# A change to a kernel

A Trainium2 kernel in raw Bass. Each change is traced through the code before it is run; then its result is given, and at the end why.

## The inputs

From the reference program:

~~~python
kernel_name = 'mk_flamingo_gated_d1_seqx_r8_52c833'
~~~

The reference program's inputs, by name, type and shape:

~~~text
x: float32 [64, 64, 256]
ctx_512: float32 [64, 64, 64]
g_xattn: float32 [1]
g_ffn: float32 [1]
L0_xattn_Wq: float32 [256, 256]
L0_xattn_Wkv_expand: float32 [512, 64]
L0_xattn_Wout: float32 [256, 256]
L0_ffn_W_up: float32 [1024, 256]
L0_ffn_b_up: float32 [1024]
L0_ffn_W_down: float32 [128, 1024]
L0_ffn_b_down: float32 [128]
L0_ffn_W_q: float32 [1024, 128]
L0_ffn_keys: float32 [8, 45, 2, 64]
L0_ffn_down_embed: float32 [2048, 128]
L0_ffn_up_embed: float32 [2048, 256]
~~~

## The kernel

This version passes the check below. Parts that the changes do not touch are left out, as marked.

~~~python
import concourse.bass as bass
from concourse import mybir
from contextlib import ExitStack
TOKENS, DM, CTX = 4096, 256, 64
SEQ, HEADS, HD = 64, 16, 16
DUP, DP = 1024, 128
RH, NK, K8 = 8, 45, 8
SLOTS = RH * K8
NE, R = 2048, 128
C = NE // R
TILE = 128
TILES = TOKENS // TILE
Q = TILE // 2
EPS = 1e-5
MASKED = -1e30
def flamingo_layer(nc, x, ctx_512, g_xattn, g_ffn, Wq, Wkv, Wout, W_up, b_up, W_down, b_down, W_r,
                   keys, down_embed, up_embed, out):
    F, H, U = mybir.dt.float32, mybir.dt.bfloat16, mybir.dt.uint32
    ALU, ACT, AX = mybir.AluOpType, mybir.ActivationFunctionType, mybir.AxisListType
    x_d = x.rearrange("b s d -> (b s) d").rearrange("(t p) d -> t p d", p=TILE)
    ctx_d = ctx_512.rearrange("b s d -> (b s) d").rearrange("(t p) d -> t p d", p=TILE)
    out_d = out.rearrange("b s d -> (b s) d").rearrange("(t p) d -> t p d", p=TILE)
    rows_d = nc.dram_tensor("expert_rows", (2, Q, 2, SLOTS), H, kind="Internal").ap()
    es = ExitStack()
    with es:
        def sb(name, shape, dt=F):
            return es.enter_context(nc.sbuf_tensor(name, shape, dt))
        def sem(name):
            return es.enter_context(nc.semaphore(name))
        ident = sb("ident", [128, 128])
        ident_h = sb("ident_h", [128, 128], H)
        causal = sb("causal", [128, 8, SEQ], H)
        head_of = sb("head_of", [128, 8])
        col_iota = sb("col_iota", [128, C], H)
        a_iota = sb("a_iota", [128, K8, 2 * SLOTS], H)
        p_iota = sb("p_iota", [128, 1])
        minus_half = sb("minus_half", [128, 1])
        gates = sb("gates", [128, 2])
        bup_sb = sb("bup_sb", [128, DUP // 128])
# ... lines 40 to 57 left out
        rstdb = sb("rstdb", [128, 1])
        xn1 = sb("xn1", [128, DM])
        xn = sb("xn", [128, DM])
        xnT = sb("xnT", [128, 2, TILE])
        ctxT = sb("ctxT", [CTX, 2, 2, SEQ])
        qT = sb("qT", [128, 2, TILE])
        k_diag = sb("k_diag", [128, 2, 2, 8, SEQ])
        v_diag = sb("v_diag", [128, 2, 8, 2, HD + 1])
        smax = sb("smax", [128, HEADS])
        P = sb("P", [128, HEADS, SEQ])
        PT = sb("PT", [128, 8, TILE])
        rsum = sb("rsum", [128, 8, 2, 1])
        oT = sb("oT", [128, 2, TILE])
        x1 = sb("x1", [128, 2, DM])
        xn2T = sb("xn2T", [128, 2, TILE])
        up_pre = P[:, :, :].rearrange("p h k -> p (h k)").rearrange("p (a t) -> p a t", a=8)
        up_t = PT
        up_act = PT
        hT = sb("hT", [DP, TILE])
        sims = sb("sims", [128, 2, 2 * RH, NK])
        z = sb("z", [R, 2, TILE, C])
        zl = sb("zl", [R, 2, TILE, C])
        zll = sb("zll", [R, 2, TILE, C], H)
        x1k = sb("x1k", [128, 2, DM])
        top = sb("top", [128, 2 * RH, K8])
# ... lines 83 to 114 left out
        banks = [es.enter_context(nc.psum_tensor(f"bank{i}", [128, 512], F)) for i in range(8)]
        bT, bD, bG0, bG1, bS0, bS1, bP0, bP1 = banks
        bG, bS, bP = (bG0, bG1), (bS0, bS1), (bP0, bP1)
        wq_n = P[:, 0:8, :].rearrange("p h k -> p (h k)").rearrange("p (a k) -> p a k", a=2)
        wo_n = P[:, 8:16, :].rearrange("p h k -> p (h k)").rearrange("p (a k) -> p a k", a=2)
        wkv_n = PT[:, 0:2, :].rearrange("p a b -> p (a b)").rearrange("p (a k) -> p a k", a=4)
        z_flat = [z[:, n, :, :].rearrange("p t c -> p (t c)") for n in range(2)]
        zl_flat = [zl[:, n, :, :].rearrange("p t c -> p (t c)") for n in range(2)]
# ... lines 123 to 126 left out
        de_n = zl_flat[0].rearrange("p (c d) -> p c d", c=C)
        keysT = z_flat[1][:, 1024:2048].rearrange("p (h n) -> p h n", h=8)[:, :, 0:NK]
        S = {n: sem(n) for n in (
            "wq_in wkvo_in wup_in wdn_in router_in de_in ue_in small_in "
            "const_step ident_ok consts gate_done wT_pe wT_dve wT_act simw_pe simw_done "
            "x_in0 x_in1 ctx_in0 ctx_in1 stats stats2 eps_ok rstd_ok xn_ok xT_pe xT_sb ctxT_sb q_pe v_pe q_sb v_sb0 v_sb1 "
            "kdiag s_pe0 s_pe1 max0 max1 exp0 exp1 pt_pe0 pt_pe1 pt_sb0 pt_sb1 av_pe rs_ok o_ok "
            "oT_pe oT_sb wo_pe x1_ok lstats lstats2 leps_ok lrstd_ok xn2_ok x2T_pe x2T_sb "
            "up_pe0 up_pe1 pre0 pre1 tanh0 tanh1 act0 act1 hid_pe hid_sb sim_pe0 sim_pe1 sim_sb0 sim_sb1 "
            "z_pe0 z_pe1 z_pe2 z_pe3 z_sb0 z_sb1 z_sb2 z_sb3 "
            "zl_ok zll_ok x1k_ok top_v top_i rep_ok sums_ok best_v best_i b_ok ab_ok eq_ok pick_ok tree4 tree2 xy_ok "
            "e_ok rci_ok rh_ok rdup_ok dif_ok ex_ok exs_ok exr_ok p_ok sm_pe sm_ok rows_out "
            "rows_in0 rows_in1 hotrT0 hotrT1 hotr_in0 hotr_in1 hotc g_pe0 g_pe1 g_pe2 g_pe3 gm0 gm1 gm2 gm3 zs0 zs1 zs2 zs3 zp_ok zt_ok u_ok uh1 uh2 uh3 ul_ok "
            "uc0 uc1 uc2 w_pe0 w_pe1 w_pe2 w_pe3 w_sb0 w_sb1 w_sb2 w_sb3 out_pe y_ok y_out0 y_out1 settled"
        ).split()}
        class Tile:
            def __init__(self, eng, t, count, pair):
                self.eng, self.t, self.pair, self.count = eng, t, pair, count
                self.later = not isinstance(t, int)
            def wait(self, name):
                self.eng.wait_ge(S[name], self.count(1))
            def wait_apart(self, name):
                self.wait(name)
                self.eng.sem_inc(S["settled"], 1)
            def wait_dma(self, name, n=1):
                self.eng.wait_ge(S[name], 16 * n * self.count(1))
            def wait_dma_side(self, name):
                self.eng.wait_ge(S[name], 16 * (self.pair + 1))
            def free(self, name, n=1):
                if self.later or self.t > 0:
                    self.eng.wait_ge(S[name], n * self.count(0))
            def free_apart(self, name, n=1):
                if self.later or self.t > 0:
                    self.eng.wait_ge(S[name], n * self.count(0))
                    self.eng.sem_inc(S["settled"], 1)
            def free2(self, name, apart=False):
                if self.later or self.t > 1:
                    self.eng.wait_ge(S[name], self.count(-1))
                    if apart:
                        self.eng.sem_inc(S["settled"], 1)
            def free_dma_side(self, name):
                if self.later or self.pair > 0:
                    self.eng.wait_ge(S[name], 16 * self.pair)
        DEPTH = 5
        def one_turn(eng, turn, i):
            tiles = [Tile(eng, i - d, lambda k, t=i - d: t + k, (i - d) // 2) if 0 <= i - d < TILES else None
                     for d in range(DEPTH)]
            turn(*tiles, (i - 1) % 2)
        def start(eng, turn, i):
            one_turn(eng, turn, i)
        def pipeline(eng, turn):
            def at(i):
                one_turn(eng, turn, i)
# ... lines 180 to 189 left out
        def top_half(ap):
            return ap.bitcast(H)[:, :, 1::2]
# ... lines 192 to 209 left out
        ATTENTION, OTHERS = range(0, 3), range(3, len(list(weight_groups())))
# ... lines 211 to 225 left out
        def _(sp):
            def turn(L, A, Fw, B, Ct, side):
# ... lines 228 to 239 left out
                if B:
                    B.wait_apart("rh_ok")
                    for half in range(2):
                        sp.dma_start(rows_d[side, :, half, :], r_h[half * Q:half * Q + Q, :]).then_inc(S["rows_out"], 16)
                    B.wait_dma("rows_out", 2)
                    sp.sem_inc(S["settled"], 1)
# ... lines 246 to 259 left out
            sp.dma_start(wkv_n, Wkv.rearrange("(a p) k -> p a k", p=128)).then_inc(S["wkvo_in"], 16)
            sp.dma_start(bup_sb[:, :], b_up.rearrange("(a p) -> p a", p=128), allow_slow_non_contiguous=True).then_inc(S["small_in"], 16)
            sp.dma_start(bdn_sb[:, :], b_down.rearrange("(p a) -> p a", a=1)).then_inc(S["small_in"], 16)
            sp.dma_start(gates[:, 0:1], g_xattn.rearrange("(a b) -> a b", b=1).to_broadcast([128, 1])).then_inc(S["small_in"], 16)
# ... lines 264 to 279 left out
        def _(pool):
            def turn(L, A, Fw, B, Ct, side):
                if B:
                    B.wait("z_sb3")
                    B.free2("g_pe3")
                    if Ct:
                        Ct.wait("uc2")
                    nc.gpsimd.tensor_tensor(zl[:, side, :, :], z[:, side, :, :], top_half(z[:, side, :, :]), ALU.subtract).then_inc(S["zl_ok"], 1)
                if B:
                    B.wait("zl_ok")
                    nc.gpsimd.tensor_tensor(zll[:, side, :, :], zl[:, side, :, :], top_half(zl[:, side, :, :]), ALU.subtract).then_inc(S["zll_ok"], 1)
                if A:
                    A.wait("leps_ok")
                    nc.gpsimd.tensor_tensor(rstdb[:, :], vepsb[:, :], minus_half[:, :], ALU.pow).then_inc(S["lrstd_ok"], 1)
                if L:
                    L.wait("eps_ok")
                    nc.gpsimd.tensor_tensor(rstd[:, :], veps[:, :], minus_half[:, :], ALU.pow).then_inc(S["rstd_ok"], 1)
            steps = [0]
            def step(ins):
                ins.then_inc(S["const_step"], 1)
                steps[0] += 1
                pool.wait_ge(S["const_step"], steps[0])
            small = dict(allow_small_or_imprecise_dtypes=True)
            step(nc.gpsimd.memset(ident[:, :], 0.0))
            step(nc.gpsimd.memset(minus_half[:, :], -0.5))
            nc.gpsimd.affine_select(out=ident[:, :], in_=ident[:, :], compare_op=ALU.not_equal, fill=1.0,
                                    base=0, pattern=[[-1, 128]], channel_multiplier=1).then_inc(S["ident_ok"], 1)
            start(pool, turn, 0)
            step(nc.gpsimd.memset(causal[:, :, :], 0.0))
            step(nc.gpsimd.memset(head_of[:, :], 1.0))
            step(nc.gpsimd.memset(v_diag[:, :, :, :, :], 0.0))
            for s in range(2):
                rows = causal[s * SEQ:s * SEQ + SEQ, :, :]
                step(nc.gpsimd.affine_select(out=rows, in_=rows, compare_op=ALU.is_ge, fill=MASKED,
                                             base=0, pattern=[[0, 8], [-1, SEQ]], channel_multiplier=1))
            for odd in range(2):
                step(nc.gpsimd.memset(v_diag[odd * 64:odd * 64 + 64, :, :, odd, HD:HD + 1], 1.0))
            step(nc.gpsimd.affine_select(out=head_of[:, :], in_=head_of[:, :], compare_op=ALU.is_ge, fill=0.0,
                                         base=0, pattern=[[-HD, 8]], channel_multiplier=1))
            step(nc.gpsimd.affine_select(out=head_of[:, :], in_=head_of[:, :], compare_op=ALU.is_ge, fill=0.0,
                                         base=HD - 1, pattern=[[HD, 8]], channel_multiplier=-1))
            pool.wait_ge(S["ident_ok"], 1)
            nc.gpsimd.tensor_copy(ident_h[:, :], ident[:, :]).then_inc(S["consts"], 1)
            start(pool, turn, 1)
            step(nc.gpsimd.memset(uc[:, :, :, :], 0.0))
            step(nc.gpsimd.iota(col_iota[:, :], pattern=[[1, C]], base=0, channel_multiplier=0, **small))
            step(nc.gpsimd.iota(a_iota[:, :, :], pattern=[[1, K8], [0, 2 * SLOTS]], base=0, channel_multiplier=0, **small))
            nc.gpsimd.iota(p_iota[:, :], pattern=[[0, 1]], base=0, channel_multiplier=1, **small).then_inc(S["consts"], 1)
            pool.wait_ge(S["simw_done"], 1)
            pipeline(pool, turn)
        @block.scalar
        def _(act):
            def turn(L, A, Fw, B, Ct, side):
                def copy(dst, src, done, scale=1.0):
                    nc.scalar.activation(dst, src, ACT.Copy, scale=scale).then_inc(S[done], 1)
                def up_bias(n):
                    Fw.wait(f"up_pe{n}")
                    Fw.wait("pt_pe1")
                    Fw.wait("av_pe")
                    for m in range(4):
                        c = 4 * n + m
                        last = nc.scalar.activation(up_pre[:, c, :], bS[n][:, 128 * m:128 * m + 128], ACT.Identity,
                                                    bias=bup_sb[:, c:c + 1])
                    last.then_inc(S[f"pre{n}"], 1)
                def up_tanh(n):
                    Fw.wait(f"pre{n}")
                    nc.scalar.activation(up_t[:, 4 * n:4 * n + 4, :], up_pre[:, 4 * n:4 * n + 4, :], ACT.Tanh,
                                         scale=0.5).then_inc(S[f"tanh{n}"], 1)
                def values(odd):
                    rows = slice(odd * 64, odd * 64 + 64)
                    A.wait("v_pe")
                    A.free("av_pe")
                    copy(v_diag[rows, :, :, odd, 0:HD],
                         bP0[rows, :].rearrange("k (b h o d) -> k b h o d", b=2, h=8, o=2)[:, :, :, odd, :], f"v_sb{odd}")
                def similarities(s):
                    Fw.free2("top_i")
                    Fw.wait(f"sim_pe{s}")
                    copy(sims[:, 1 - side, RH * s:RH * s + RH, :], bP[s][:, 0:RH * NK].rearrange("t (h k) -> t h k", h=RH), f"sim_sb{s}")
                def exps(half):
                    A.wait(f"max{half}")
                    if Fw:
                        Fw.wait("act1")
                    for h in range(8 * half, 8 * half + 8):
                        last = nc.scalar.activation(P[:, h, :], bS[half][:, SEQ * (h % 8):SEQ * (h % 8) + SEQ], ACT.Exp,
                                                    bias=smax[:, h:h + 1])
                    last.then_inc(S[f"exp{half}"], 1)
                def probs_T(n):
                    A.wait(f"pt_pe{n}")
                    if Fw:
                        Fw.wait("hid_pe")
                    copy(PT[:, 4 * n:4 * n + 4, :], bP[n][:, :].rearrange("p (a t) -> p a t", a=4), f"pt_sb{n}")
                def coef_copy(k):
                    Ct.wait(f"w_pe{k}")
                    if k == 0:
                        Ct.free("out_pe")
                    copy(coef[:, :, :, 16 * k:16 * k + 16], bG[k % 2][:, :].rearrange("r (q h c) -> r c h q", q=16, h=2), f"w_sb{k}")
                def z_copy(n):
                    if n == 0:
                        Fw.free2("g_pe3")
                        Fw.free2("zll_ok")
                    Fw.wait(f"z_pe{n}")
                    copy(z[:, 1 - side, :, 4 * n:4 * n + 4], bS[n % 2][:, :].rearrange("r (c t) -> r t c", c=4), f"z_sb{n}")
                if A:
                    A.wait("xT_pe")
                    A.free("q_pe")
                    copy(xnT[:, :, :], bT[:, 0:256].rearrange("p (a t) -> p a t", a=2), "xT_sb")
                    A.wait("xT_pe")
                    A.free("v_pe")
                    copy(ctxT[:, :, :, :], bT[0:CTX, 256:384].rearrange("l (b k) -> l b k", b=2)
                         .unsqueeze(2).to_broadcast([CTX, 2, 2, SEQ]), "ctxT_sb")
                if Fw:
                    up_bias(0)
                    up_tanh(0)
                if A:
                    A.wait("q_pe")
                    A.free("s_pe1")
                    copy(qT[:, :, :], bD[:, 0:256].rearrange("p (a t) -> p a t", a=2), "q_sb")
                    A.wait("q_pe")
                    A.free("s_pe1")
                    for h in range(8):
                        last = nc.scalar.activation(k_diag[:, :, :, h, :], bD[:, 256:512].rearrange("p (a b k) -> p a b k", a=2, b=2),
                                                    ACT.Copy, scale=head_of[:, h:h + 1])
                    last.then_inc(S["kdiag"], 1)
                    values(0)
                if Fw:
                    up_bias(1)
                if B:
                    B.wait("x1_ok")
                    B.free_dma_side(f"y_out{side}")
                    copy(x1k[:, side, :], x1[:, side, :], "x1k_ok")
                if Fw:
                    up_tanh(1)
                if A:
                    values(1)
                    exps(0)
                if Fw:
                    Fw.wait("hid_pe")
                    Fw.free("z_pe3")
                    nc.scalar.activation(hT[:, :], bD[:, 0:TILE], ACT.Identity, bias=bdn_sb[:, 0:1]).then_inc(S["hid_sb"], 1)
                if Ct:
                    Ct.wait("zp_ok")
                    nc.scalar.activation(zt[:, :], zp[:, :], ACT.Tanh, scale=0.5).then_inc(S["zt_ok"], 1)
                if Fw:
                    similarities(0)
                if A:
                    exps(1)
                if Fw:
                    similarities(1)
                    z_copy(0)
                if A:
                    probs_T(0)
                    probs_T(1)
                if Fw:
                    z_copy(1)
                if Ct:
                    coef_copy(0)
                    coef_copy(1)
                    coef_copy(2)
                if A:
                    A.wait("oT_pe")
                    A.free("wo_pe")
                    copy(oT[:, :, :], bT[:, 0:256].rearrange("p (a t) -> p a t", a=2), "oT_sb")
                if Ct:
                    coef_copy(3)
                if Fw:
                    z_copy(2)
                    z_copy(3)
                if B:
                    B.wait("top_i")
                    B.free("pick_ok")
                    copy(top_rep[:, :, :, :], topi[:, :, :].rearrange("p l a -> p a l").unsqueeze(3).to_broadcast([128, K8, 2 * RH, K8]), "rep_ok")
                    B.wait("dif_ok")
                    B.free("p_ok")
                    nc.scalar.activation(ex[:, :, :], dif[:, :, :], ACT.Exp).then_inc(S["ex_ok"], 1)
                if A:
                    A.wait("x2T_pe")
                    A.free("up_pe1")
                    copy(xn2T[:, :, :], bT[:, 0:256].rearrange("p (a t) -> p a t", a=2), "x2T_sb")
                if B:
                    B.wait("sm_pe")
# ... lines 460 to 465 left out
                    last.then_inc(S["sm_ok"], 1)
            act.wait_ge(S["small_in"], 64)
            nc.scalar.activation(gates[:, :], gates[:, :], ACT.Tanh).then_inc(S["gate_done"], 1)
            act.wait_ge(S["gate_done"], 1)
            nc.scalar.activation(gates[:, 1:2], gates[:, 1:2], ACT.Copy, scale=0.5).then_inc(S["gate_done"], 1)
            start(act, turn, 0)
            move_weights(act, 1, ATTENTION)
            start(act, turn, 1)
            move_weights(act, 1, OTHERS)
            act.wait_ge(S["simw_done"], 1)
            pipeline(act, turn)
        @block.vector
        def _(dve):
            def turn(L, A, Fw, B, Ct, side):
                cs = 1 - side
                def gathered(k):
                    Ct.wait(f"g_pe{k}")
                    Ct.wait("hotc")
                    if k < 2:
                        Ct.free(f"zs{k + 2}")
                    else:
                        Ct.wait(f"zs{k - 2}")
                    for half in range(2):
                        rows = slice(64 * half, 64 * half + 64)
                        last = nc.vector.tensor_tensor(picked[rows, k % 2, :, :],
                                                       bG[k % 2][rows, :].rearrange("s (q h c) -> s q h c", q=16, h=2)[:, :, half, :],
                                                       hot_c[rows, 16 * k:16 * k + 16, :], ALU.mult)
                    last.then_inc(S[f"gm{k}"], 1)
                def gathered_sum(k):
                    Ct.wait(f"gm{k}")
                    nc.vector.tensor_reduce(zs[:, 16 * k:16 * k + 16], picked[:, k % 2, :, :], AX.X, ALU.add).then_inc(S[f"zs{k}"], 1)
                def hot_T(part):
                    qs = slice(part * Q // 2, (part + 1) * Q // 2)
                    Ct.wait_dma(f"rows_in{part}")
                    nc.vector.tensor_scalar(hot_rT[:, qs, :], hot_rT[:, qs, :], p_iota[:, 0:1], None, ALU.is_equal).then_inc(S[f"hotrT{part}"], 1)
                def coef_parts(n):
                    Ct.wait(f"uh{n + 1}")
                    Ct.free("w_pe3")
                    for half in range(2):
                        rows = slice(64 * half, 64 * half + 64)
                        last = nc.vector.tensor_tensor(uc[rows, n, :, C * half:C * half + C].rearrange("s q (c b) -> s q c b", b=2),
                                                       hot_c[rows, :, :].rearrange("s q (c b) -> s q c b", b=2),
                                                       u_h[rows, n, :, :].unsqueeze(2).to_broadcast([64, Q, C // 2, 2]), ALU.mult)
                    last.then_inc(S[f"uc{n}"], 1)
                def scores_max(half):
                    hs = slice(8 * half, 8 * half + 8)
                    A.wait(f"s_pe{half}")
                    nc.vector.reduce_max(smax[:, hs], bS[half][:, :].rearrange("p (h k) -> p h k", h=8), AX.X,
                                         negate=True).then_inc(S[f"max{half}"], 1)
                def up_silu(n):
                    Fw.wait(f"tanh{n}")
                    nc.vector.scalar_tensor_tensor(up_act[:, 4 * n:4 * n + 4, :], up_t[:, 4 * n:4 * n + 4, :], 1.0,
                                                   up_pre[:, 4 * n:4 * n + 4, :], ALU.add, ALU.mult).then_inc(S[f"act{n}"], 1)
                av = bD[:, 0:8 * 2 * (HD + 1)].rearrange("q (h o d) -> q h o d", h=8, o=2)
                if Ct:
                    Ct.wait("sm_ok")
# ... lines 522 to 525 left out
                    hot_T(0)
                if Fw:
                    up_silu(0)
                if Ct:
                    hot_T(1)
                    gathered(0)
                    gathered_sum(0)
                if A:
                    scores_max(0)
                if Ct:
                    gathered(1)
                if Fw:
                    up_silu(1)
                if Ct:
                    gathered_sum(1)
                    gathered(2)
                    gathered(3)
                    gathered_sum(2)
                    gathered_sum(3)
                    Ct.wait("zs3")
                    nc.vector.tensor_tensor(zp[:, :], zs[:, :], p_sm[:, cs, :], ALU.mult).then_inc(S["zp_ok"], 1)
                if Ct:
                    Ct.wait("zt_ok")
                    nc.vector.scalar_tensor_tensor(u[:, :], zt[:, :], 1.0, zp[:, :], ALU.add, ALU.mult).then_inc(S["u_ok"], 1)
                if A:
                    scores_max(1)
                if Ct:
                    Ct.wait("u_ok")
                    nc.vector.tensor_copy(u_h[:, 0, :, :], u[:, :].unsqueeze(2).to_broadcast([128, Q, 2])).then_inc(S["uh1"], 1)
                    Ct.wait("uh1")
                    nc.vector.tensor_tensor(u_l[:, :], u[:, :], u_h[:, 0, :, 0], ALU.subtract).then_inc(S["ul_ok"], 1)
                    Ct.wait("ul_ok")
# ... lines 558 to 574 left out
                if A:
                    A.wait("av_pe")
                    nc.vector.reciprocal(rsum[:, :, :, :], av[:, :, :, HD:HD + 1]).then_inc(S["rs_ok"], 1)
                if B:
                    B.wait_apart("best_v")
# ... lines 580 to 582 left out
                if A:
                    A.wait("rs_ok")
                    A.free("x2T_pe")
                    nc.vector.tensor_tensor(xn[:, :].rearrange("q (h o d) -> q h o d", h=8, o=2), av[:, :, :, 0:HD],
                                            rsum[:, :, :, :].to_broadcast([128, 8, 2, HD]), ALU.mult).then_inc(S["o_ok"], 1)
                if B:
                    B.wait_apart("top_v")
# ... lines 590 to 656 left out
                if B:
                    B.wait("ex_ok")
                    nc.vector.reduce_sum(exs[:, :, 0], ex[:, :, :], AX.X).then_inc(S["exs_ok"], 1)
                    B.wait("exs_ok")
                    nc.vector.reciprocal(exr[:, :, :], exs[:, :, :]).then_inc(S["exr_ok"], 1)
# ... lines 662 to 698 left out
        def _(pe):
            mm = nc.tensor.matmul
            def turn(L, A, Fw, B, Ct, side):
                cs = 1 - side
                def gather(k):
                    if k % 2 == 0:
                        Ct.wait(f"hotrT{k // 2}")
                    if k == 0:
                        Ct.wait("zll_ok")
                        Ct.free("y_ok")
                    elif k == 1:
                        Ct.wait("sm_ok")
                    if k >= 2:
                        Ct.wait(f"gm{k - 2}")
                    parts = [zz[:, cs, :, :].bitcast(H)[:, :, 1::2] for zz in (z, zl)] + [zll[:, cs, :, :]]
                    for q in range(16 * k, 16 * k + 16):
                        for n, part in enumerate(parts):
                            last = mm(bG[k % 2][:, 32 * (q - 16 * k):32 * (q - 16 * k) + 32], hot_rT[:, q, :],
                                      part.rearrange("r (h q) c -> r h q c", h=2)[:, :, q, :], start=(n == 0), stop=(n == 2))
                    last.then_inc(S[f"g_pe{k}"], 1)
                def scatter(k):
                    if k == 0:
                        for n in range(3):
                            Ct.wait(f"uc{n}")
                    Ct.wait_dma(f"hotr_in{k // 2}")
                    Ct.wait(f"gm{k + 2}" if k < 2 else f"w_sb{k - 2}")
                    for q in range(16 * k, 16 * k + 16):
                        for n in range(3):
                            last = mm(bG[k % 2][:, 32 * (q - 16 * k):32 * (q - 16 * k) + 32], hot_r[:, q, :], uc[:, n, q, :],
                                      start=(n == 0), stop=(n == 2))
                    last.then_inc(S[f"w_pe{k}"], 1)
                def up(n):
                    Fw.wait("x2T_sb")
                    Fw.free(f"z_sb{2 + n}")
                    for m in range(4):
                        c = 4 * n + m
                        for k in range(2):
                            last = mm(bS[n][:, 128 * m:128 * m + 128], WupT[:, k, 128 * c:128 * c + 128], xn2T[:, k, :],
                                      start=(k == 0), stop=(k == 1))
                    last.then_inc(S[f"up_pe{n}"], 1)
                def scores(half):
                    A.wait("q_sb")
                    if Fw:
                        Fw.wait(f"pre{half}")
                    mm(bS[half][:, :], ident_h[:, :], causal[:, :, :].rearrange("p h k -> p (h k)"), start=True, stop=False)
                    A.wait("kdiag")
                    for s in range(2):
                        last = mm(bS[half][64 * s:64 * s + 64, :], qT[:, half, 64 * s:64 * s + 64],
                                  k_diag[:, half, s, :, :].rearrange("p h k -> p (h k)"), start=False, stop=True)
                    last.then_inc(S[f"s_pe{half}"], 1)
                def dense(n):
                    Fw.wait("hid_sb")
                    if n >= 2:
                        Fw.wait(f"z_sb{n - 2}")
                    elif A:
                        A.wait(f"exp{n}")
                    for m in range(4):
                        c = 4 * n + m
                        last = mm(bS[n % 2][:, 128 * m:128 * m + 128], deT[:, R * c:R * c + R], hT[:, :], start=True, stop=True)
                    last.then_inc(S[f"z_pe{n}"], 1)
                def similarity(s):
                    Fw.wait("hid_sb")
                    if s == 0 and A:
                        A.wait("v_sb0")
                        A.wait("v_sb1")
                    if s == 1:
                        Fw.wait("pt_sb1")
                    mm(bP[s][:, 0:RH * NK], hT[:, :], simW[:, s, :], start=True, stop=True).then_inc(S[f"sim_pe{s}"], 1)
                def probs_T(n):
                    A.wait(f"exp{n}")
                    if Fw:
                        Fw.wait(f"sim_sb{n}")
                    for j in range(4):
                        hp = 4 * n + j
                        last = nc.tensor.transpose(bP[n][:, 128 * j:128 * j + 128],
                                                   P[:, 2 * hp:2 * hp + 2, :].rearrange("p h k -> p (h k)"), ident[:, :])
                    last.then_inc(S[f"pt_pe{n}"], 1)
                if A:
                    A.wait("xn_ok")
                    A.wait_dma_side(f"ctx_in{side}")
                    A.free("x2T_sb")
                    for k in range(2):
                        nc.tensor.transpose(bT[:, 128 * k:128 * k + 128], xn1[:, 128 * k:128 * k + 128], ident[:, :])
# ... lines 782 to 784 left out
                if A:
                    A.wait("xT_sb")
                    A.wait("ctxT_sb")
                    A.free("x1_ok")
                    for m in range(2):
                        mm(bD[:, 256 + 128 * m:384 + 128 * m], WkvT[:, 128 * m:128 * m + 128], ctxT[:, :, 0, :], start=True, stop=True)
                    for m in range(2):
                        for k in range(2):
                            last = mm(bD[:, 128 * m:128 * m + 128], WqT[:, k, 128 * m:128 * m + 128], xnT[:, k, :], start=(k == 0), stop=(k == 1))
                    last.then_inc(S["q_pe"], 1)
                if Fw:
                    up(1)
                if A:
                    A.free("pt_sb0")
                    A.wait("ctxT_sb")
                    for s in range(2):
                        last = mm(bP0[:, 256 * s:256 * s + 256], ctxT[:, s, :, :].rearrange("l d k -> l (d k)"), WkvT[:, DM:2 * DM],
                                  start=True, stop=True)
                    last.then_inc(S["v_pe"], 1)
                if Ct:
                    gather(0)
                if A:
                    scores(0)
                if Ct:
                    gather(1)
                    gather(2)
                    gather(3)
                if Fw:
                    if A:
                        A.wait("q_sb")
                    for c in range(DUP // 128):
                        if c % 4 == 0:
                            Fw.wait(f"act{c // 4}")
                        last = mm(bD[:, 0:TILE], WdT[:, c, :], up_act[:, c, :], start=(c == 0), stop=(c == DUP // 128 - 1))
                    last.then_inc(S["hid_pe"], 1)
                if A:
                    scores(1)
                if Fw:
                    similarity(0)
                    similarity(1)
                if A:
                    probs_T(0)
                if Fw:
                    dense(0)
                    dense(1)
                if A:
                    probs_T(1)
                if Fw:
                    dense(2)
                if A:
                    A.wait("pt_sb0")
                    A.wait("pt_sb1")
                    A.wait("v_sb1")
                    A.wait("q_sb")
                    if Fw:
                        Fw.wait("hid_sb")
                    for s in range(2):
                        for hp in range(8):
                            last = mm(bD[64 * s:64 * s + 64, 34 * hp:34 * hp + 34], PT[:, hp, 64 * s:64 * s + 64],
                                      v_diag[:, s, hp, :, :].rearrange("p o d -> p (o d)"), start=True, stop=True)
                    last.then_inc(S["av_pe"], 1)
                if Ct:
                    scatter(0)
                    scatter(1)
                    scatter(2)
                if A:
                    A.wait("o_ok")
                    for k in range(2):
                        last = nc.tensor.transpose(bT[:, 128 * k:128 * k + 128], xn[:, 128 * k:128 * k + 128], ident[:, :])
# ... lines 854 to 856 left out
                if A:
                    A.wait("oT_sb")
                    for k in range(2):
                        last = mm(bD[:, 0:DM], oT[:, k, :], WoT[:, k, :], start=(k == 0), stop=(k == 1))
                    last.then_inc(S["wo_pe"], 1)
                if Fw:
# ... lines 863 to 883 left out
            def transpose_weights(numbers):
                for n in numbers:
                    arrived, transfers, srcs, dst, scale = groups[n]
                    pe.wait_ge(S[arrived], 16 * transfers)
                    if n >= 8:
                        pe.wait_ge(S["wT_act" if n % 2 else "wT_dve"], (n - 8) // 2 + 1)
                    for j, s in enumerate(srcs):
                        rows = s.shape[0]
                        last = nc.tensor.transpose(banks[n % 8][0:s.shape[1], 128 * j:128 * j + rows], s, ident[0:rows, 0:rows])
                    last.then_inc(S["wT_pe"], 1)
# ... lines 894 to 911 left out
_INS = ["x", "ctx_512", "g_xattn", "g_ffn", "L0_xattn_Wq", "L0_xattn_Wkv_expand", "L0_xattn_Wout", "L0_ffn_W_up",
        "L0_ffn_b_up", "L0_ffn_W_down", "L0_ffn_b_down", "L0_ffn_W_q", "L0_ffn_keys", "L0_ffn_down_embed",
        "L0_ffn_up_embed"]
def kernel(**inputs):
# ... lines 916 to 921 left out
    for name in _INS:
        a = _np.ascontiguousarray(inputs[name])
        arrays[f"in_{name}"] = a
        args.append(nc.dram_tensor(f"in_{name}", a.shape, _mybir.dt.from_np(a.dtype), kind="ExternalInput").ap())
    args.append(nc.dram_tensor("out", (64, 64, 256), _mybir.dt.float32, kind="ExternalOutput").ap())
# ... lines 927 to 930 left out
~~~

## The check

Each version is built for the chip and then run in the instruction-level simulator with its race detector on. The run must end, and the outputs must be finite and agree with the reference within bounds. A version can fail by a data race, a semaphore race, a deadlock, NaN or inf, wrong values, a read of memory that it has not written, or a refusal by the build. The simulator fills memory that was never written with NaN and refuses most reads of bytes that still belong to an earlier tile.

## Change 1, to the kernel above

~~~diff
--- before.py
+++ after.py
@@ -30,7 +30,7 @@
         ident = sb("ident", [128, 128])
         ident_h = sb("ident_h", [128, 128], H)
         causal = sb("causal", [128, 8, SEQ], H)
-        head_of = sb("head_of", [128, 8])
+        head_of = sb("head_of", [128, 4])
         col_iota = sb("col_iota", [128, C], H)
         a_iota = sb("a_iota", [128, K8, 2 * SLOTS], H)
         p_iota = sb("p_iota", [128, 1])
@@ -61,18 +61,18 @@
         xnT = sb("xnT", [128, 2, TILE])
         ctxT = sb("ctxT", [CTX, 2, 2, SEQ])
         qT = sb("qT", [128, 2, TILE])
-        k_diag = sb("k_diag", [128, 2, 2, 8, SEQ])
+        k_diag = sb("k_diag", [128, 2, 2, 4, SEQ])
         v_diag = sb("v_diag", [128, 2, 8, 2, HD + 1])
         smax = sb("smax", [128, HEADS])
         P = sb("P", [128, HEADS, SEQ])
         PT = sb("PT", [128, 8, TILE])
+        up_act = sb("up_act", [128, 8, TILE])
         rsum = sb("rsum", [128, 8, 2, 1])
         oT = sb("oT", [128, 2, TILE])
         x1 = sb("x1", [128, 2, DM])
         xn2T = sb("xn2T", [128, 2, TILE])
         up_pre = P[:, :, :].rearrange("p h k -> p (h k)").rearrange("p (a t) -> p a t", a=8)
-        up_t = PT
-        up_act = PT
+        up_t = up_act
         hT = sb("hT", [DP, TILE])
         sims = sb("sims", [128, 2, 2 * RH, NK])
         z = sb("z", [R, 2, TILE, C])
@@ -130,7 +130,7 @@
             "wq_in wkvo_in wup_in wdn_in router_in de_in ue_in small_in "
             "const_step ident_ok consts gate_done wT_pe wT_dve wT_act simw_pe simw_done "
             "x_in0 x_in1 ctx_in0 ctx_in1 stats stats2 eps_ok rstd_ok xn_ok xT_pe xT_sb ctxT_sb q_pe v_pe q_sb v_sb0 v_sb1 "
-            "kdiag s_pe0 s_pe1 max0 max1 exp0 exp1 pt_pe0 pt_pe1 pt_sb0 pt_sb1 av_pe rs_ok o_ok "
+            "kdiag s_pe max0 max1 exp0 exp1 pt_pe0 pt_pe1 pt_sb0 pt_sb1 av_pe rs_ok o_ok "
             "oT_pe oT_sb wo_pe x1_ok lstats lstats2 leps_ok lrstd_ok xn2_ok x2T_pe x2T_sb "
             "up_pe0 up_pe1 pre0 pre1 tanh0 tanh1 act0 act1 hid_pe hid_sb sim_pe0 sim_pe1 sim_sb0 sim_sb1 "
             "z_pe0 z_pe1 z_pe2 z_pe3 z_sb0 z_sb1 z_sb2 z_sb3 "
@@ -314,10 +314,12 @@
                                              base=0, pattern=[[0, 8], [-1, SEQ]], channel_multiplier=1))
             for odd in range(2):
                 step(nc.gpsimd.memset(v_diag[odd * 64:odd * 64 + 64, :, :, odd, HD:HD + 1], 1.0))
-            step(nc.gpsimd.affine_select(out=head_of[:, :], in_=head_of[:, :], compare_op=ALU.is_ge, fill=0.0,
-                                         base=0, pattern=[[-HD, 8]], channel_multiplier=1))
-            step(nc.gpsimd.affine_select(out=head_of[:, :], in_=head_of[:, :], compare_op=ALU.is_ge, fill=0.0,
-                                         base=HD - 1, pattern=[[HD, 8]], channel_multiplier=-1))
+            for s in range(2):
+                rows = head_of[s * 64:s * 64 + 64, :]
+                step(nc.gpsimd.affine_select(out=rows, in_=rows, compare_op=ALU.is_ge, fill=0.0,
+                                             base=0, pattern=[[-HD, 4]], channel_multiplier=1))
+                step(nc.gpsimd.affine_select(out=rows, in_=rows, compare_op=ALU.is_ge, fill=0.0,
+                                             base=HD - 1, pattern=[[HD, 4]], channel_multiplier=-1))
             pool.wait_ge(S["ident_ok"], 1)
             nc.gpsimd.tensor_copy(ident_h[:, :], ident[:, :]).then_inc(S["consts"], 1)
             start(pool, turn, 1)
@@ -335,7 +337,7 @@
                 def up_bias(n):
                     Fw.wait(f"up_pe{n}")
                     Fw.wait("pt_pe1")
-                    Fw.wait("av_pe")
+                    Fw.free("hid_pe")
                     for m in range(4):
                         c = 4 * n + m
                         last = nc.scalar.activation(up_pre[:, c, :], bS[n][:, 128 * m:128 * m + 128], ACT.Identity,
@@ -359,15 +361,14 @@
                     A.wait(f"max{half}")
                     if Fw:
                         Fw.wait("act1")
-                    for h in range(8 * half, 8 * half + 8):
-                        last = nc.scalar.activation(P[:, h, :], bS[half][:, SEQ * (h % 8):SEQ * (h % 8) + SEQ], ACT.Exp,
-                                                    bias=smax[:, h:h + 1])
+                    for n in range(8):
+                        h = 8 * (n // 4) + 4 * half + n % 4
+                        last = nc.scalar.activation(P[:, h, :], bS[half][:, SEQ * n:SEQ * n + SEQ], ACT.Exp, bias=smax[:, h:h + 1])
                     last.then_inc(S[f"exp{half}"], 1)
                 def probs_T(n):
                     A.wait(f"pt_pe{n}")
-                    if Fw:
-                        Fw.wait("hid_pe")
-                    copy(PT[:, 4 * n:4 * n + 4, :], bP[n][:, :].rearrange("p (a t) -> p a t", a=4), f"pt_sb{n}")
+                    A.free("av_pe")
+                    copy(PT[:, :, :].rearrange("p (a g j) t -> p g a j t", a=2, g=2)[:, n, :, :, :], bP[n][:, :].rearrange("p (a j t) -> p a j t", a=2, j=2), f"pt_sb{n}")
                 def coef_copy(k):
                     Ct.wait(f"w_pe{k}")
                     if k == 0:
@@ -392,26 +393,28 @@
                     up_tanh(0)
                 if A:
                     A.wait("q_pe")
-                    A.free("s_pe1")
+                    A.free("s_pe")
                     copy(qT[:, :, :], bD[:, 0:256].rearrange("p (a t) -> p a t", a=2), "q_sb")
                     A.wait("q_pe")
-                    A.free("s_pe1")
-                    for h in range(8):
+                    A.free("s_pe")
+                    for h in range(4):
                         last = nc.scalar.activation(k_diag[:, :, :, h, :], bD[:, 256:512].rearrange("p (a b k) -> p a b k", a=2, b=2),
                                                     ACT.Copy, scale=head_of[:, h:h + 1])
                     last.then_inc(S["kdiag"], 1)
+                if Fw:
+                    up_bias(1)
+                    up_tanh(1)
+                if A:
                     values(0)
-                if Fw:
-                    up_bias(1)
+                    values(1)
                 if B:
                     B.wait("x1_ok")
                     B.free_dma_side(f"y_out{side}")
                     copy(x1k[:, side, :], x1[:, side, :], "x1k_ok")
-                if Fw:
-                    up_tanh(1)
-                if A:
-                    values(1)
+                if A:
                     exps(0)
+                    exps(1)
+                    probs_T(0)
                 if Fw:
                     Fw.wait("hid_pe")
                     Fw.free("z_pe3")
@@ -419,18 +422,14 @@
                 if Ct:
                     Ct.wait("zp_ok")
                     nc.scalar.activation(zt[:, :], zp[:, :], ACT.Tanh, scale=0.5).then_inc(S["zt_ok"], 1)
-                if Fw:
+                if A:
+                    probs_T(1)
+                if Fw:
+                    z_copy(0)
+                    z_copy(1)
                     similarities(0)
-                if A:
-                    exps(1)
-                if Fw:
                     similarities(1)
-                    z_copy(0)
-                if A:
-                    probs_T(0)
-                    probs_T(1)
-                if Fw:
-                    z_copy(1)
+                    z_copy(2)
                 if Ct:
                     coef_copy(0)
                     coef_copy(1)
@@ -442,7 +441,6 @@
                 if Ct:
                     coef_copy(3)
                 if Fw:
-                    z_copy(2)
                     z_copy(3)
                 if B:
                     B.wait("top_i")
@@ -508,9 +506,9 @@
                                                        u_h[rows, n, :, :].unsqueeze(2).to_broadcast([64, Q, C // 2, 2]), ALU.mult)
                     last.then_inc(S[f"uc{n}"], 1)
                 def scores_max(half):
-                    hs = slice(8 * half, 8 * half + 8)
-                    A.wait(f"s_pe{half}")
-                    nc.vector.reduce_max(smax[:, hs], bS[half][:, :].rearrange("p (h k) -> p h k", h=8), AX.X,
+                    A.wait("s_pe")
+                    nc.vector.reduce_max(smax[:, :].rearrange("p (a g h) -> p g a h", a=2, g=2)[:, half, :, :],
+                                         bS[half][:, :].rearrange("p (a h k) -> p a h k", a=2, h=4), AX.X,
                                          negate=True).then_inc(S[f"max{half}"], 1)
                 def up_silu(n):
                     Fw.wait(f"tanh{n}")
@@ -529,14 +527,14 @@
                 if Ct:
                     hot_T(1)
                     gathered(0)
+                if Fw:
+                    up_silu(1)
+                if A:
+                    scores_max(0)
+                    scores_max(1)
+                if Ct:
+                    gathered(1)
                     gathered_sum(0)
-                if A:
-                    scores_max(0)
-                if Ct:
-                    gathered(1)
-                if Fw:
-                    up_silu(1)
-                if Ct:
                     gathered_sum(1)
                     gathered(2)
                     gathered(3)
@@ -547,8 +545,6 @@
                 if Ct:
                     Ct.wait("zt_ok")
                     nc.vector.scalar_tensor_tensor(u[:, :], zt[:, :], 1.0, zp[:, :], ALU.add, ALU.mult).then_inc(S["u_ok"], 1)
-                if A:
-                    scores_max(1)
                 if Ct:
                     Ct.wait("u_ok")
                     nc.vector.tensor_copy(u_h[:, 0, :, :], u[:, :].unsqueeze(2).to_broadcast([128, Q, 2])).then_inc(S["uh1"], 1)
@@ -736,16 +732,20 @@
                             last = mm(bS[n][:, 128 * m:128 * m + 128], WupT[:, k, 128 * c:128 * c + 128], xn2T[:, k, :],
                                       start=(k == 0), stop=(k == 1))
                     last.then_inc(S[f"up_pe{n}"], 1)
-                def scores(half):
+                def scores():
                     A.wait("q_sb")
-                    if Fw:
-                        Fw.wait(f"pre{half}")
-                    mm(bS[half][:, :], ident_h[:, :], causal[:, :, :].rearrange("p h k -> p (h k)"), start=True, stop=False)
                     A.wait("kdiag")
-                    for s in range(2):
-                        last = mm(bS[half][64 * s:64 * s + 64, :], qT[:, half, 64 * s:64 * s + 64],
-                                  k_diag[:, half, s, :, :].rearrange("p h k -> p (h k)"), start=False, stop=True)
-                    last.then_inc(S[f"s_pe{half}"], 1)
+                    for g in range(2):
+                        if Fw:
+                            Fw.wait(f"pre{g}")
+                        mm(bS[g][:, :], ident_h[:, :], causal[:, :, :].rearrange("p h k -> p (h k)"), start=True, stop=False)
+                    for half in range(2):
+                        for g in range(2):
+                            rows = slice(64 * g, 64 * g + 64)
+                            for s in range(2):
+                                last = mm(bS[g][64 * s:64 * s + 64, 256 * half:256 * half + 256], qT[rows, half, 64 * s:64 * s + 64],
+                                          k_diag[rows, half, s, :, :].rearrange("p h k -> p (h k)"), start=False, stop=half == 1)
+                    last.then_inc(S["s_pe"], 1)
                 def dense(n):
                     Fw.wait("hid_sb")
                     if n >= 2:
@@ -758,18 +758,19 @@
                     last.then_inc(S[f"z_pe{n}"], 1)
                 def similarity(s):
                     Fw.wait("hid_sb")
-                    if s == 0 and A:
-                        A.wait("v_sb0")
-                        A.wait("v_sb1")
-                    if s == 1:
-                        Fw.wait("pt_sb1")
+                    Fw.free(f"sim_sb{s}")
+                    if A:
+                        A.wait(f"pt_sb{s}")
                     mm(bP[s][:, 0:RH * NK], hT[:, :], simW[:, s, :], start=True, stop=True).then_inc(S[f"sim_pe{s}"], 1)
                 def probs_T(n):
                     A.wait(f"exp{n}")
+                    if n == 0:
+                        A.wait("v_sb0")
+                        A.wait("v_sb1")
                     if Fw:
-                        Fw.wait(f"sim_sb{n}")
+                        Fw.free(f"sim_sb{n}")
                     for j in range(4):
-                        hp = 4 * n + j
+                        hp = 4 * (j // 2) + 2 * n + j % 2
                         last = nc.tensor.transpose(bP[n][:, 128 * j:128 * j + 128],
                                                    P[:, 2 * hp:2 * hp + 2, :].rearrange("p h k -> p (h k)"), ident[:, :])
                     last.then_inc(S[f"pt_pe{n}"], 1)
@@ -796,6 +797,8 @@
                     up(1)
                 if A:
                     A.free("pt_sb0")
+                    if Fw:
+                        Fw.free("sim_sb0")
                     A.wait("ctxT_sb")
                     for s in range(2):
                         last = mm(bP0[:, 256 * s:256 * s + 256], ctxT[:, s, :, :].rearrange("l d k -> l (d k)"), WkvT[:, DM:2 * DM],
@@ -804,11 +807,13 @@
                 if Ct:
                     gather(0)
                 if A:
-                    scores(0)
+                    scores()
                 if Ct:
                     gather(1)
                     gather(2)
                     gather(3)
+                if A:
+                    probs_T(0)
                 if Fw:
                     if A:
                         A.wait("q_sb")
@@ -818,19 +823,10 @@
                         last = mm(bD[:, 0:TILE], WdT[:, c, :], up_act[:, c, :], start=(c == 0), stop=(c == DUP // 128 - 1))
                     last.then_inc(S["hid_pe"], 1)
                 if A:
-                    scores(1)
-                if Fw:
-                    similarity(0)
-                    similarity(1)
-                if A:
-                    probs_T(0)
+                    probs_T(1)
                 if Fw:
                     dense(0)
                     dense(1)
-                if A:
-                    probs_T(1)
-                if Fw:
-                    dense(2)
                 if A:
                     A.wait("pt_sb0")
                     A.wait("pt_sb1")
@@ -843,6 +839,10 @@
                             last = mm(bD[64 * s:64 * s + 64, 34 * hp:34 * hp + 34], PT[:, hp, 64 * s:64 * s + 64],
                                       v_diag[:, s, hp, :, :].rearrange("p o d -> p (o d)"), start=True, stop=True)
                     last.then_inc(S["av_pe"], 1)
+                if Fw:
+                    similarity(0)
+                    similarity(1)
+                    dense(2)
                 if Ct:
                     scatter(0)
                     scatter(1)
~~~

### Trace

1. The diff, hunk by hunk.
- `head_of` shrinks to [128,4], `k_diag` to 4 head slots; `up_act` becomes its own [128,8,128] tensor, `up_t = up_act`.
- Semaphores `s_pe0`, `s_pe1` merge into `s_pe`.
- Pool: `head_of` is selected per 64-partition half.
- ACT `up_bias`: `Fw.wait("av_pe")` becomes `Fw.free("hid_pe")`.
- ACT `exps`: new head map; `probs_T`: `A.free("av_pe")` replaces the `hid_pe` wait, new PT view.
- ACT turn: reordered; four `k_diag` copies.
- DVE `scores_max`: waits `s_pe`, permuted `smax`; half 1 moves earlier.
- PE `scores()`: both banks, K=64 matmuls on `rows`; `similarity` and `probs_T` get new waits and a new `hp` map.
- PE v matmul gains `Fw.free("sim_sb0")`; the PE turn is reordered.

2. Stage counts. In turn i, A is tile i−1 and Fw tile i−2. `A.wait` needs i, `A.free` i−1, `Fw.wait` i−1, `Fw.free` i−2. For a semaphore incremented in the Fw stage, turn i's increment makes it i−1, so `Fw.free` means the previous turn's increment. Fw is absent only in turn 1, and A is absent in turn 33. The bodies of `pipeline`, `move_weights` and parts of `turn` are left out.

3. Index maps. Column block m of q and k holds heads 8m+p//16. The new `head_of[p,j]` keeps j == (p%64)//16; the `causal` loop slices Pool rows the same way with base 0. Bank g, half a, slot j contracts rows 64g..64g+63 and yields head 8a+4g+j at columns 256a+64j. In `exps(g)`, n=4a+j gives h=8a+4g+j: g=1, n=5 gives h=13 at columns 320..383. The `smax` view `(a g h)` puts the same index. `probs_T(1)` takes hp = 2, 3, 6, 7, that is heads 4–7 and 12–15, which `exps(1)` writes. The PT view gives hp=4a+2g+jj against bank position 2a+jj: j=3, n=1 is hp 7 on both sides. The maps agree.

4. Accumulation flags. The mask matmul has `start=True` over all of `bS[g]`, setting every written-bit; the score matmuls accumulate on it. `stop=half == 1` leaves the half-0 columns without `last_mm`; the Trainium skill (PSUM — Partial Sum Buffer) states that flag has no observable effect on hardware.

5. Row tiles. Rows 0–63 write `bS0` only, rows 64–127 write `bS1` only, so two row tiles never share a bank. `lhsT` and `rhs` both start at partition 64g; outputs start at 0 or 64. The preceding mask matmul is full-array, and matmuls start and end in program order.

6. Space. Per partition `up_act` adds 4096 bytes; `k_diag` drops from 8192 to 4096; `head_of` drops 16. No growth.

7. Deadlock? PE v needs the previous turn's `sim_sb0`. `scores` needs `q_sb`, `kdiag`, `pre0`, `pre1`; ACT gives these after `q_pe` and `up_pe1`, both earlier on PE. DVE order: `gathered(0)` (g_pe0, before scores), `up_silu(1)` (`tanh1`), `scores_max`, `gathered(1..3)`. PE `gather(2)` needs `gm0`, `gather(3)` needs `gm1`, after `s_pe` and `g_pe1`. PE `probs_T(0)` needs `exp0`, `v_sb0`, `v_sb1`, all free of later PE work. ACT's hT needs `hid_pe`, which follows `probs_T(0)` on PE. The `zt` step needs `zp_ok`, fed by gathers already issued. `av` needs `pt_sb1`, which ACT issues after `zt`. `z_copy(2)` needs `dense(2)`, which needs `z_sb0`; the similarities precede it on both engines. `dense(3)` is unprinted and precedes `z_copy(3)` as before. No cycle appears.

8. `up_act`. Is `up_tanh(n)` ordered after the previous hid matmul read it? `up_bias` waits `Fw.free("hid_pe")` and `up_tanh` follows on ACT; for tile 0 there is no earlier reader. Silu waits `tanh{n}`; hid waits `act0` at c=0 and `act1` at c=4. First writer is `up_tanh`, before any read.

9. PT. The write in `probs_T(n)` must follow the previous `av` read: `A.free("av_pe")`. The two writes are disjoint by g. `av` waits both `pt_sb`. `wkv_n` in `PT[:,0:2]` is consumed by weight transposes before q, which lies upstream.

10. P. `up_bias` writes P after `Fw.wait("pt_pe1")`, the previous turn's last transpose, which ends after `probs_T(0)`'s. `exps` waits `act1`; `act0` is earlier on DVE and was issued behind its own wait, and `exps(0)` used the same wait before. `up_pre[:,4:8]` is P heads 8–15, read by `up_silu(1)`, closed by `act1`.

11. `bS` banks. Mask write into `bS[g]` waits `pre{g}`. In turn 1 there is no Fw and the unprinted weight code precedes it. `exps(g)` waits `max{g}`, so DVE has left that bank; ACT on `bS0` beside DVE on `bS1` is two banks. `dense(0)`, `dense(1)` wait `exp0`, `exp1`; `dense(2)` waits `z_sb0`. `up(n)` waits the previous `z_sb{2+n}`. In turn 2 `Fw.t` is 0 and that wait is skipped; is turn 1's `exps` read ordered before `up`? `up` waits `x2T_sb`, which ACT increments later than `exps`.

12. `bP0`. Sequence per turn: v write, `values` reads, transposes, `probs_T` copy, similarity, `similarities` copy. v waits `A.free("pt_sb0")` and `Fw.free("sim_sb0")`; turn 3 needs 1, given in turn 2. Transposes wait `v_sb0` and `v_sb1`. Similarity waits `A.wait("pt_sb0")`. In turn 33 A is absent: `Fw.free("sim_sb0")` needs 31, and tile 31's `pt_sb0` was waited by `av` in turn 32.

13. `bP1`. `probs_T(1)` waits `Fw.free("sim_sb1")` for the previous similarity copy. The previous `pt_sb1` was waited by the previous `av` on PE. `similarity(1)` waits this turn's `pt_sb1`.

14. `bD`. The hid write to `bD[:,0:128]` waits only `q_sb`, while `k_diag` copies read `bD[:,256:512]` in the same bank. `scores()` precedes hid on PE and waits `kdiag`, which closes it. `av` waits `hid_sb`. The unprinted final matmuls keep their place.

15. `hT`, `v_diag`, `qT`. The hT write waits `Fw.free("z_pe3")`; the previous turn's similarities are issued before `dense(2)`, and `dense(2)` waits nothing on `dense(3)`, so `dense(3)` follows them provided it sits in the unprinted tail after `scatter(2)`, where the old order after `dense(2)` places it. `values` waits `A.free("av_pe")`; `av` waits `v_sb1`, and `probs_T(0)` waited `v_sb0`. `qT` and `k_diag` writes wait `A.free("s_pe")`, incremented once per tile by the last score matmul.

16. `smax` and DVE moves. `scores_max` overwrites `smax` after `s_pe`, which follows `q_sb`, issued on ACT after the previous `exps`; PE also waited the previous `exp0`, `exp1`. `gathered(1)` writes `picked` side 1, `gathered_sum(0)` reads side 0. `gathered(2)` waits `zs0`. `sims` keeps `Fw.free2("top_i")`; `z` keeps its waits in `z_copy(0)`.

17. Weighing. No certain fault appears. The riskiest new access is the reuse of `bP0` by v, transposes and similarity, closed by `Fw.free("sim_sb0")`, the `v_sb` waits and `A.wait(f"pt_sb{s}")`. Residual risk lies in the row-tiled accumulation after the full-array mask matmul and in same-engine orderings the detector may judge strictly. The version is expected to pass.

Verdict before the run: it passes the check (chance of passing: 66 in 100).

### Result

The version passed the check. It also gave the right result on a Trainium2 chip.

## Why change 1 passed

A near version failed with a data race:

~~~text
PsumBankConflict: PSUM bank conflict (core 0): DVE READ(bank4) and the earlier PE WRITE(bank4) both use PSUM bank 4, partitions 0-31, and nothing orders them: the earlier instruction is PE instruction #30 and engine DVE is only synchronized with PE instructions through #29.
Prior Instruction I-3096 :  PE Matmult out=[dt.float32@bank4_set+256:[[512, 64], [1, 256]]] in=[dt.float32@k_diag_set+512:[[1024, 64], [1, 256]], dt.float32@qT_set+128:[[256, 64], [1, 64]]] start_tensor_calc=False stop_tensor_calc=True tile_size=(64, 64) tile_position=(0, 0) 
[cut]
~~~

From that version to this one (the hunks that bear on the fault; 6 others are left out):

~~~diff
--- before.py
+++ after.py
@@ -131,5 +131,5 @@
             "const_step ident_ok consts gate_done wT_pe wT_dve wT_act simw_pe simw_done "
             "x_in0 x_in1 ctx_in0 ctx_in1 stats stats2 eps_ok rstd_ok xn_ok xT_pe xT_sb ctxT_sb q_pe v_pe q_sb v_sb0 v_sb1 "
-            "kdiag s_pe0 s_pe1 max0 max1 exp0 exp1 pt_pe0 pt_pe1 pt_sb0 pt_sb1 av_pe rs_ok o_ok "
+            "kdiag s_pe max0 max1 exp0 exp1 pt_pe0 pt_pe1 pt_sb0 pt_sb1 av_pe rs_ok o_ok "
             "oT_pe oT_sb wo_pe x1_ok lstats lstats2 leps_ok lrstd_ok xn2_ok x2T_pe x2T_sb "
             "up_pe0 up_pe1 pre0 pre1 tanh0 tanh1 act0 act1 hid_pe hid_sb sim_pe0 sim_pe1 sim_sb0 sim_sb1 "
@@ -507,10 +507,8 @@
                     last.then_inc(S[f"uc{n}"], 1)
                 def scores_max(half):
-                    A.wait(f"s_pe{half}")
-                    for g in range(2):
-                        h = 8 * half + 4 * g
-                        last = nc.vector.reduce_max(smax[:, h:h + 4], bS[g][:, 256 * half:256 * half + 256].rearrange("p (h k) -> p h k", h=4),
-                                                    AX.X, negate=True)
-                    last.then_inc(S[f"max{half}"], 1)
+                    A.wait("s_pe")
+                    nc.vector.reduce_max(smax[:, :].rearrange("p (a g h) -> p g a h", a=2, g=2)[:, half, :, :],
+                                         bS[half][:, :].rearrange("p (a h k) -> p a h k", a=2, h=4), AX.X,
+                                         negate=True).then_inc(S[f"max{half}"], 1)
                 def up_silu(n):
                     Fw.wait(f"tanh{n}")
@@ -749,6 +745,6 @@
                             for s in range(2):
                                 last = mm(bS[g][64 * s:64 * s + 64, 256 * half:256 * half + 256], qT[rows, half, 64 * s:64 * s + 64],
-                                          k_diag[rows, half, s, :, :].rearrange("p h k -> p (h k)"), start=False, stop=True)
-                        last.then_inc(S[f"s_pe{half}"], 1)
+                                          k_diag[rows, half, s, :, :].rearrange("p h k -> p (h k)"), start=False, stop=half == 1)
+                    last.then_inc(S["s_pe"], 1)
                 def dense(n):
                     Fw.wait("hid_sb")
~~~

The weak place is the pair of score banks. `scores()` loops `half` outside `g`, so both passes write both `bS0` and `bS1`: half 0 into columns 0–255, half 1 into 256–511. No reader may enter a bank until the last score matmul into it ends: the sixth of the eight for `bS0`, the eighth for `bS1`.

The single `last.then_inc(S["s_pe"], 1)` after both loops, with `A.wait("s_pe")` in `scores_max`, gives that order. The Trainium skill (TensorE: Matmul & The Clock Gate) states that matmuls end in program order, so one increment on the last suffices. `exps` follows through `max{half}` and reads `bS[half]` alone.

The near version incremented `s_pe{half}` after each half. `scores_max(0)` waited for `s_pe0` and read `bS[g][:, 0:256]` while half 1 could still be writing. The message names that write: I-3096, `bank4_set+256`, `k_diag_set+512`, `qT_set+128`, that is `bS0`, half 1, g 0, s 0. The message has DVE synchronized through PE instruction #29, one before that write (#30): the last matmul of half 0, which carried `s_pe0`. That fits the first `reduce_max` of `scores_max(0)`, the one on `bS0`; the message is cut before naming it.

The rule comes from the Trainium skill (PSUM — Partial Sum Buffer), and the message agrees: two engines on one bank and quadrant collide even at disjoint columns. The near version on a chip: not run.

In the kernel before the change, `scores(half)` wrote only `bS[half]`, so a semaphore per half covered a whole bank.

The trace in hindsight. Step 2 is false as written: Fw is also absent in turn 0 and after turn 33, and A in turn 0 and after turn 33; turn 1 is only the one turn with A and no Fw, turn 33 the one with Fw and no A. Step 14's "waits only `q_sb`" leaves out the `act0` and `act1` waits of the hid matmuls. The other numbers hold. Steps 3, 5 and 16 carry the pass: index maps, one row tile per bank, and `scores_max` behind `s_pe`. No step asked why `s_pe` must follow both halves; step 11 skipped the PE-write against DVE-read pair, and step 17 ranked `bP0` riskiest. Steps 7, 9, 11, 14 and 15 rested on left-out lines (`dense(3)`, the weight transposes, the final matmuls); step 15's reason for placing `dense(3)` was a guess. The simulator pass settles the doubt over same-engine orderings for the checker. The right result on the chip supports the row-tiled accumulation after the mask matmul for that run.

To carry over. When a matmul loop is rearranged so that one pass writes column ranges of several PSUM banks, list for each bank its last writer and check that the semaphore a ScalarE or VectorE reader waits on is incremented at or after that matmul. Disjoint columns in the same bank and quadrant give no protection.
